# A change to a kernel

A Trainium2 kernel in raw Bass. Each change is traced through the code before it is run; then its result is given, and at the end why.

## The inputs

From the reference program:

~~~python
kernel_name = 'mk_decoder_preln_d1_seqx_r8_63ef2a'
~~~

The reference program's inputs, by name, type and shape:

~~~text
x: float32 [16, 256, 128]
ctx_1024: float32 [16, 64, 128]
mask_1x1xSxS2_ik0: int32 [1, 1, 256, 64]
L0_attn_ln_g: float32 [128]
L0_attn_ln_b: float32 [128]
L0_attn_W_in: float32 [512, 128]
L0_attn_W_x: float32 [96, 256]
L0_attn_W_dt: float32 [256, 64]
L0_attn_b_dt: float32 [256]
L0_attn_W_out: float32 [128, 256]
L0_attn_conv_w: float32 [256, 1, 4]
L0_attn_conv_b: float32 [256]
L0_attn_A_log: float32 [256, 16]
L0_attn_D_param: float32 [256]
L0_attn_alpha: float32 [1]
L0_xattn_w_q: float32 [128, 128]
L0_xattn_b_q: float32 [128]
L0_xattn_w_k: float32 [128, 128]
L0_xattn_b_k: float32 [128]
L0_xattn_w_v: float32 [128, 128]
L0_xattn_b_v: float32 [128]
L0_xattn_w_o: float32 [128, 128]
L0_xattn_b_o: float32 [128]
L0_ffn_W1: float32 [8, 128, 512]
L0_ffn_b1: float32 [8, 512]
L0_ffn_W2: float32 [8, 512, 128]
L0_ffn_b2: float32 [8, 128]
L0_ffn_Wg: float32 [128, 8]
L0_ffn_bg: float32 [8]
~~~

## The kernel

This version passes the check below. Parts that the changes do not touch are left out, as marked.

~~~python
import concourse.bass as bass
from concourse import mybir
from contextlib import ExitStack
ALU = mybir.AluOpType
ACT = mybir.ActivationFunctionType
BF16 = mybir.dt.bfloat16
F32 = mybir.dt.float32
I32 = mybir.dt.int32
U32 = mybir.dt.uint32
AX = mybir.AxisListType
P = 128
BATCH, SEQ, D = 16, 256, 128
DI, NST, DTR, TAPS = 256, 16, 64, 4
KEYS, HEADS, HD = 64, 16, 8
EXPERTS, HID = 8, 512
NB = 2
TOK = NB * SEQ
ROUNDS = BATCH // NB
DT = DI // P
NC = 4
CHUNKS = NB * NST // NC
STEPS = CHUNKS * DT
RING = 4
LAG = 2
# ... lines 25 to 29 left out
HC = HID // P
# ... lines 31 to 33 left out
class Marks:
    def __init__(self, sem, names):
        self.sem, self.names = sem, names.split()
    def at(self, name, r):
        return r * len(self.names) + self.names.index(name) + 1
    def all(self, r):
        return (r + 1) * len(self.names)
def decoder(nc, x, ctx_in, mask, ln_g, ln_b, W_in, W_x, W_dt, b_dt, W_out, conv_w, conv_b, A_log, D_param,
            alpha, w_q, b_q, w_k, b_k, w_v, b_v, w_o, b_o, W1, b1, W2, b2, Wg, bg,
            c_ident, c_center, c_mean, c_pick, c_pickmax, c_blk, c_iota, out):
    with ExitStack() as es:
        def sb(name, shape, dt=F32):
# ... lines 46 to 50 left out
        ident = sb("ident", [P, P])
        identb = sb("identb", [P, P], BF16)
        center = sb("center", [P, P])
        mean = sb("mean", [P, P])
# ... lines 55 to 60 left out
        E = sb("E", [P, NB, HP, SEQ])
        spare = E[:, :, :, :].rearrange("p b g s -> p (b g s)")
# ... lines 63 to 78 left out
        b1T = sb("b1T", [P, EXPERTS * HC])
# ... lines 80 to 93 left out
        onerow = sb("onerow", [1, P])
# ... lines 95 to 98 left out
        keep = sb("keep", [P, QT, KEYS])
        kany = sb("kany", [P, QT])
        kanyb = borrow(P, QT * P).rearrange("p (t m) -> p t m", t=QT)
# ... lines 102 to 108 stand in the diff
        xin = sb("xin", [P, TOK // P, D])
        xT = sb("xT", [P, TOK])
        sq = sb("sq", [P, TOK])
        rstd = sb("rstd", [P, TOK])
        xn = sb("xn", [P, TOK])
# ... lines 114 to 117 left out
        dtr = sb("dtr", [DTR, TOK])
# ... lines 119 to 130 left out
        yd = sb("yd", [P, DT, SEQ])
# ... lines 132 to 141 left out
        sqt = sb("sqt", [P, TOK])
        xq = sqt
        rstdt = sb("rstdt", [P, TOK])
# ... lines 145 to 148 left out
        rden = rstdt
        oT = sb("oT", [P, TOK])
        x2o = sb("x2o", [P, TOK])
# ... lines 152 to 157 stand in the diff
        lmax = sb("lmax", [P, TOK // P])
        lsum = sb("lsum", [P, TOK // P])
        top = sb("top", [P, TOK // P, 8])
        topi = sb("topi", [P, TOK // P, 8], U32)
        topf = sb("topf", [P, TOK // P, 2])
        gap = sb("gap", [P, TOK // P])
# ... lines 164 to 170 stand in the diff
        Y = ps("Y", [P, DT, SEQ])
        M = [ps("M0", [P, 512]), ps("M1", [P, 512])]
# ... lines 173 to 178 stand in the diff
        s_tc = sem("s_tc")
        s_pre = sem("s_pre")
        s_prea = sem("s_prea")
        s_pres = sem("s_pres")
        s_w1 = sem("s_w1")
        s_w2 = sem("s_w2")
        s_x = sem("s_x")
        s_c = sem("s_c")
        Ap = Marks(sem("Ap"), "tr cen1 var1 cen2 var2 cv0 cv1 rs0 rs1 wx wbc dt0 dt1")
        Aa = Marks(sem("Aa"), "xT sq1 ln1 rs1 sq2 ln2 rs2 h0 xh0 xh1 sr0 sr1 dtr S1 S2 az0 ea0 L0 S3 az1 ea1 L1")
        Av = Marks(sem("Av"), "xn h0a r1 zp0 r2 zp1")
        Ag = Marks(sem("Ag"), "xr dt0 dx0 dt1 dx1")
# ... lines 191 to 197 left out
        s_yd = sem("s_yd")
# ... lines 199 to 201 left out
        Tp = Marks(sem("Tp"), "ctr cen kv var q s0 s1 s2 s3 m st00 st01 st10 st11 o wo")
        Ta = Marks(sem("Ta"), "cT cT2 sq KT v ln rs m e00 e01 e10 e11 ld rd")
        Tv = Marks(sem("Tv"), "xq q mx0 mx1 mx2 mx3 ma mb mc md me n x2")
        Tg = Marks(sem("Tg"), "kb0 kb1")
        Fp = Marks(sem("Fp"), "cen var g x2 wT b2")
        Fa = Marks(sem("Fa"), "sq ln rs e ge wT")
        s_h = sem("s_h")
        s_hr = sem("s_hr")
        s_o = sem("s_o")
        s_ac = sem("s_ac")
        Fv = Marks(sem("Fv"), "xf mx sb x2 pe0 rs pr " + " ".join(f"{w}{t}" for w in "ti" for t in range(TOK // P))
                   + " tf gap gs w0 w1 h0 h1 g0 g1 wsel b2")
        s_x2 = sem("s_x2")
        s_x2in = [sem(f"s_x2in{q}") for q in range(2)]
        s_out = [sem(f"s_out{q}") for q in range(2)]
        xd = x.rearrange("b s d -> (b s) d")
        od = out.rearrange("b s d -> (b s) d")
# ... lines 219 to 249 left out
        def rounds(eng, body, drain):
            body(0, 0, ln=True, nxt=True, prev=False, tail=False)
            body(1, 1, ln=True, nxt=True, prev=True, tail=False)
            with eng.Fori(2, ROUNDS - 2, 2) as r:
                body(r, 0, ln=True, nxt=True, prev=True, tail=True)
# ... lines 255 to 266 stand in the diff
            body(ROUNDS - 1, 1, nxt=False)
        NTT = TOK // P
        TRIO = ((0, 1), (4, 5)), ((2, 3), (6, 7))
        def later(r, i=0, first=1):
            return not isinstance(r, int) or r > 0 or i >= first
# ... lines 272 to 274 left out
        def _(sp):
            for dst, src in loads:
                sp.dma_start(dst, src, allow_slow_non_contiguous=True).then_inc(s_w, 16)
            def load_x(r):
                if not isinstance(r, int) or r:
                    sp.wait_ge(Ap.sem, Ap.at("tr", r - 1))
                sp.dma_start(xin[:, :, :], xd[bass.ds(r * TOK, TOK), :].rearrange("(n p) d -> p n d", p=P)).then_inc(s_x, 16)
            def load_c(r):
                if not isinstance(r, int) or r:
                    sp.wait_ge(Tp.sem, Tp.at("ctr", r - 1))
                sp.dma_start(cin[:, :], cd[bass.ds(r * NB * KEYS, NB * KEYS), :]).then_inc(s_c, 16)
# ... lines 286 to 291 stand in the diff
            load_x(1)
            load_x(2)
            load_x(3)
            load_c(1)
            with sp.Fori(4, ROUNDS) as r:
                load_c(r - 2)
                store_x2(r - 4)
                load_x(r)
# ... lines 300 to 327 stand in the diff
                sp.wait_ge(s_out[q], 8 * ROUNDS)
        @block.tensor
        def _(pe):
            def mm(o, l, r_, start=True, stop=True, **kw):
                return pe.matmul(o, l, r_, start=start, stop=stop, **kw)
            pe.wait_ge(s_w, WALL)
            pe.wait_ge(s_pre, 1 + DT * TAPS)
            for i, (src, _, rows, cols) in enumerate(turns):
                if i >= 2:
                    pe.wait_ge(s_tc, i - 1)
                pe.transpose(T[i % 2][0:cols, 0:rows], src, ident[0:rows, 0:rows]).then_inc(s_tr, 1)
# ... lines 339 to 344 left out
            def turn_x(r):
                pe.wait_ge(s_x, 16 * (r + 1))
                if later(r):
                    pe.wait_ge(Av.sem, Av.all(r - 1))
                for t in range(NTT):
                    m = pe.transpose(M[1][:, t * P:(t + 1) * P], xin[:, t, :], ident[:, :])
                m.then_inc(Ap.sem, 1)
            def center_x(r, n):
                if n == 1:
                    pe.wait_ge(Aa.sem, Aa.at("xT", r))
                    mm(M[0][:, :], center[:, :], xT[:, :]).then_inc(Ap.sem, 1)
                else:
                    pe.wait_ge(Av.sem, Av.at("xn", r))
# ... lines 358 to 382 left out
                    pe.wait_ge(Aa.sem, Aa.at("dtr", r))
# ... lines 384 to 406 left out
            def mixer_out(r):
                pe.wait_ge(s_gy, 4 * (r + 1))
                for d in range(DT):
                    m = mm(T[0][:, :], woutT[:, d, :], gy[:, d, :], start=d == 0, stop=d == DT - 1)
                m.then_inc(s_wo, 1)
# ... lines 412 to 414 left out
                    pe.wait_ge(Tv.sem, Tv.at("x2", r - 1))
# ... lines 416 to 430 left out
            def queries(r):
                pe.wait_ge(Tv.sem, Tv.at("xq", r))
                mm(T[1][:, :], attT[:, 0, :], xq[:, :]).then_inc(Tp.sem, 1)
# ... lines 434 to 444 left out
            def turn_max(r):
                pe.wait_ge(Tv.sem, Tv.at("me", r))
                for i in range(NB * QT):
                    m = pe.transpose(Tb[0:96, i * P:(i + 1) * P], nm[:, i, :, :], identb[:, :])
                m.then_inc(Tp.sem, 1)
            def scores_t(r, b, g):
# ... lines 451 to 463 left out
                m.then_inc(Tp.sem, 1)
            def values(r):
                pe.wait_ge(Ta.sem, Ta.at("e11", r))
                for b in range(NB):
                    for p in range(2):
                        for to, w in ((T[0], Vg[:, b, :, :]), (T[1], None)):
                            for j in range(P // GW):
                                hp = 2 * j + p
                                m = mm(to[j * GW:(j + 1) * GW, b * SEQ:(b + 1) * SEQ], ones[:, p, :] if w is None else w[:, hp, :],
                                       E[:, b, hp, :], start=p == 0, stop=p == 1, skip_group_check=True)
                m.then_inc(Tp.sem, 1)
# ... lines 475 to 480 stand in the diff
                        scores_t(r - 2, 1, k)
                    if k == 2:
                        values(r - 2)
                    if k == 4:
                        att_out(r - 2)
# ... lines 486 to 519 left out
                if ln:
                    if k == 12:
                        turn_x(r + 2)
                    if k == 13:
                        center_x(r + 2, 1)
                    if k == 14:
# ... lines 526 to 531 stand in the diff
                variance_x(0, n)
            conv(0, 0)
            conv(0, 1)
# ... lines 535 to 546 left out
            def sums(r, q, k, prev):
                if k >= LAG and (not isinstance(r, int) or r < ROUNDS):
                    sum_states(r, q, k - LAG)
                elif k < LAG and prev:
                    sum_states(r - 1, 1 - q, k - LAG + STEPS)
            def body(r, q, ln, nxt, prev, tail):
                for k in range(STEPS):
                    if k < LAG or k % (STEPS // NB) != LAG:
                        sums(r, q, k, prev)
                        slot(r, q, k, ln, nxt, prev, tail)
                    else:
                        slot(r, q, k, ln, nxt, prev, tail)
                        sums(r, q, k, prev)
                    if k + 4 < STEPS:
# ... lines 561 to 620 stand in the diff
                        up(r, q, e + 1)
                    if nxt:
                        route_pe(r + 1, 1 - q, e)
# ... lines 624 to 628 left out
        def _(act):
            A = act.activation
            act.preload_act_table_set(EXP_LN)
            act.wait_ge(s_w, WALL)
            A(Aneg[:, :, :], alog[:, :, :], ACT.Exp).then_inc(s_prea, 1)
            for i, (src, dst, rows, cols) in enumerate(turns):
                act.wait_ge(s_tr, i + 1)
                v = T[i % 2][0:cols, 0:rows]
                if isinstance(dst, int):
                    A(wdtrT[:, dst, :], v[:, 0:DTR], ACT.Copy)
                    A(wbcT[:, dst, :, :], v[:, DTR:96].unsqueeze(1).to_broadcast([P, 3, 2 * NST]), ACT.Copy).then_inc(s_tc, 1)
                else:
                    A(dst, v, ACT.Copy).then_inc(s_tc, 1)
            def square(producer, name, r, mk, bank, to):
                act.wait_ge(producer.sem, producer.at(name, r))
                A(to[:, :], bank, ACT.Square).then_inc(mk.sem, 1)
            def inverse_root(producer, name, r, mk, ln, bank, to):
                act.wait_ge(producer.sem, producer.at(name, r))
                A(to[:, :], bank, ACT.Ln, bias=epsc[:, 0:1]).then_inc(mk.sem, 1)
                act.wait_ge(mk.sem, mk.at(ln, r))
                A(to[:, :], to[:, :], ACT.Exp, scale=-0.5).then_inc(mk.sem, 1)
            def copy_x(r):
                act.wait_ge(Ap.sem, Ap.at("tr", r))
                if not isinstance(r, int) or r:
                    act.wait_ge(Ag.sem, Ag.at("xr", r - 1))
# ... lines 654 to 706 left out
            def copy_c(r):
                act.wait_ge(Tp.sem, Tp.at("ctr", r))
                src = T[1][:, 0:P].rearrange("p (b k) -> p b k", b=NB)
                A(cT[:, :, :], src, ACT.Copy).then_inc(Ta.sem, 1)
# ... lines 711 to 713 left out
            def copy_kv(r):
                act.wait_ge(Tp.sem, Tp.at("kv", r))
                if not isinstance(r, int) or r:
                    act.wait_ge(Tg.sem, Tg.at("kb1", r - 1))
                A(KT[:, :, :], T[1][:, 0:P].rearrange("p (b k) -> p b k", b=NB), ACT.Identity, bias=bk[:, 0:1]).then_inc(Ta.sem, 1)
                if not isinstance(r, int) or r:
                    act.wait_ge(Tp.sem, Tp.at("o", r - 1))
# ... lines 721 to 727 left out
            def copy_max(r):
                act.wait_ge(Tp.sem, Tp.at("m", r))
                A(nmT[:, :], Tb[0:96, 0:NB * SEQ], ACT.Copy).then_inc(Ta.sem, 1)
            def exps(r, b, g):
                act.wait_ge(Tp.sem, Tp.at(f"st{b}{g}", r))
                for h in range(2):
                    hp = TRIO[g][h][0]
                    m = A(E[:, b, hp:hp + 2, :], T[h][:, :].rearrange("p (i s) -> p i s", i=2), ACT.Exp)
                m.then_inc(Ta.sem, 1)
            def weight_sums(r):
                act.wait_ge(Tp.sem, Tp.at("o", r))
# ... lines 739 to 744 stand in the diff
                        exps(r - 2, 1, k)
                    if k == 2:
                        weight_sums(r - 2)
                if prev:
# ... lines 749 to 772 left out
                if ln:
                    if k == 12:
                        copy_x(r + 2)
                    if k == 13:
                        square(Ap, "cen1", r + 2, Aa, M[0][:, :], sq)
                    if k == 14:
# ... lines 779 to 784 stand in the diff
                square(Ap, f"cen{n}", 0, Aa, M[0][:, :], sq)
                inverse_root(Ap, f"var{n}", 0, Aa, f"ln{n}", M[1][:, :], rstd)
            scan_input(0)
# ... lines 788 to 804 left out
            def body(r, q, ln, nxt, prev, tail):
                for k in range(STEPS):
                    more = k + 3 < STEPS
                    if more or nxt:
                        rr, qq, kk = (r, q, k + 3) if more else (r + 1, 1 - q, k + 3 - STEPS)
# ... lines 810 to 840 stand in the diff
                        relus(r, e + 1)
                    if nxt:
                        route_act(r + 1, 1 - q, e)
# ... lines 844 to 847 left out
        def _(pool):
            TT = pool.tensor_tensor
            def residual(r, q):
                pool.wait_ge(Av.sem, Av.at("xn", r))
                if not isinstance(r, int) or r >= 2:
                    pool.wait_ge(s_x1, r - 1)
                TT(xres[:, q, :], xT[:, :], xn[:, :], ALU.add).then_inc(Ag.sem, 1)
            def steps_x(r, q, d):
                pool.wait_ge(Aa.sem, Aa.at(f"L{d}", r))
                pool.wait_ge(Av.sem, Av.at(f"zp{d}", r))
                TT(dtm[:, q, d, :], dtm[:, q, d, :], soft[:, d, :], ALU.add).then_inc(Ag.sem, 1)
                pool.wait_ge(Ag.sem, Ag.at(f"dt{d}", r))
                TT(dtx[:, q, d, :], dtm[:, q, d, :], xh[:, q, d, :], ALU.mult).then_inc(Ag.sem, 1)
            def inputs(r, q, k):
# ... lines 862 to 864 left out
                if k < DT:
                    pool.wait_ge(Ag.sem, Ag.at(f"dx{d}", r))
                if later(r, k, RING):
                    pool.wait_ge(s_sc, r * STEPS + k - RING + 1)
                TT(u[:, k % RING, :, :], Bs[:, (k // 2) % 2, :, :],
                   dtx[:, q, d, b * SEQ:(b + 1) * SEQ].unsqueeze(1).to_broadcast([P, NC, SEQ]), ALU.mult).then_inc(s_u, 1)
            def gate(r, q, b):
                for d in range(DT):
# ... lines 873 to 875 left out
                    TT(gy[:, d, b * SEQ:(b + 1) * SEQ], yd[:, d, :], sres[:, q, d, b * SEQ:(b + 1) * SEQ], ALU.mult).then_inc(s_gy, 1)
            def key_blocks(r, b):
                pool.wait_ge(Ta.sem, Ta.at("KT", r))
                TT(Kbd[:, b, :, :], KT[:, b, :].unsqueeze(1).to_broadcast([P, HEADS, KEYS]),
                   blk[:, :].unsqueeze(2).to_broadcast([P, HEADS, KEYS]), ALU.mult).then_inc(Tg.sem, 1)
            def slot(r, q, k, ln, nxt, prev, tail):
                if k == 11 and (not isinstance(r, int) or r < ROUNDS):
                    gate(r, q, 0)
                if prev:
                    if k == 3:
                        gate(r - 1, 1 - q, 1)
                    if 7 <= k < 9:
                        key_blocks(r - 1, k - 7)
                if nxt:
                    if k == 5:
                        residual(r + 1, 1 - q)
                    if 10 <= k < 12:
                        steps_x(r + 1, 1 - q, k - 10)
# ... lines 894 to 899 left out
            def body(r, q, ln, nxt, prev, tail):
                for k in range(STEPS):
                    if k + 2 < STEPS:
                        inputs(r, q, k + 2)
# ... lines 904 to 910 stand in the diff
            v.memset(ones[:, :, :], 0.0).then_inc(s_pres, 1)
            v.wait_ge(s_pres, 1)
            for i in range(2):
# ... lines 914 to 920 left out
            v.memset(onerow[:, :], 1.0).then_inc(s_pre, 1)
            v.wait_ge(s_w, WALL)
            for d in range(DT):
                for k in range(TAPS):
                    v.tensor_scalar(win_tap[:, d * TAPS + k, :], win_nat[:, d, :], convw[:, d, k:k + 1], None, ALU.mult).then_inc(s_pre, 1)
# ... lines 926 to 948 left out
            def normed(r, n):
                v.wait_ge(Aa.sem, Aa.at(f"rs{n}", r))
                if n == 1:
                    v.tensor_tensor(xn[:, :], M[0][:, :], rstd[:, :], ALU.mult).then_inc(Av.sem, 1)
                else:
                    v.scalar_tensor_tensor(xn2[:, :], M[0][:, :], gv[:, 0:1], rstd[:, :], ALU.mult, ALU.mult).then_inc(Av.sem, 1)
            def rest(r, q, n):
                if n == 1:
                    v.wait_ge(Aa.sem, Aa.at("S1", r))
                    v.tensor_tensor(left[:, :], M[1][0:96, :], S[:, q, :], ALU.subtract).then_inc(Av.sem, 1)
                else:
                    v.wait_ge(Aa.sem, Aa.at("S2", r))
                    v.tensor_tensor(left[64:96, :], left[64:96, :], S[64:96, q, :], ALU.subtract).then_inc(Av.sem, 1)
            def positive(r, q, d):
                v.wait_ge(Aa.sem, Aa.at(f"az{d}", r))
                v.tensor_scalar(dtm[:, q, d, :], M[d][:, :], bdt[:, d:d + 1], 0.0, ALU.add, ALU.max).then_inc(Av.sem, 1)
            def scan(r, k):
                g = r * STEPS + k
                v.wait_ge(s_ex, g + 1)
                v.wait_ge(s_u, g + 1)
                if later(r, k, 2):
                    v.wait_ge(s_pd, g - 1)
                v.tensor_tensor_scan(hst[:, k % 2].rearrange("p n s -> p (n s)"), dA[:, k % RING].rearrange("p n s -> p (n s)"),
                                     u[:, k % RING].rearrange("p n s -> p (n s)"), 0.0, ALU.mult, ALU.add).then_inc(s_sc, 1)
            def times_c(r, k):
                g = r * STEPS + k
                v.wait_ge(s_sc, g + 1)
                v.wait_ge(s_cp, (r * CHUNKS + k // 2 + 1) * PIECES)
                if later(r, k, RING):
                    v.wait_ge(s_ns, g - RING + 1)
                v.tensor_tensor(prod[:, k % RING, :, :], hst[:, k % 2, :, :], Cs[:, (k // 2) % 2, :, :], ALU.mult).then_inc(s_pd, 1)
            def skip(r, q, b):
                v.wait_ge(s_ns, r * STEPS + 8 * (b + 1))
                if b or not isinstance(r, int) or r:
                    v.wait_ge(s_gy, r * 4 + 2 * b)
                for d in range(DT):
                    v.scalar_tensor_tensor(yd[:, d, :], xh[:, q, d, b * SEQ:(b + 1) * SEQ], dpar[:, d:d + 1], Y[:, d, :],
                                           ALU.mult, ALU.add).then_inc(s_yd, 1)
            def mixer_out(r, q):
                v.wait_ge(s_wo, r + 1)
                if later(r):
                    v.wait_ge(Tv.sem, Tv.at("x2", r - 1))
                v.scalar_tensor_tensor(x1T[:, :], T[0][:, :], alph[:, 0:1], xres[:, q, :], ALU.mult, ALU.add).then_inc(s_x1, 1)
            def att_normed(r):
                v.wait_ge(Ta.sem, Ta.at("rs", r))
                v.tensor_tensor(xq[:, :], T[0][:, :], rstdt[:, :], ALU.mult).then_inc(Tv.sem, 1)
            def queries(r):
                v.wait_ge(Tp.sem, Tp.at("q", r))
                v.scalar_tensor_tensor(qT[:, :, :], T[1][:, :].rearrange("p (b s) -> p b s", b=NB), bq[:, 0:1],
                                       KA[:, :].unsqueeze(1).to_broadcast([P, NB, SEQ]), ALU.add, ALU.mult).then_inc(Tv.sem, 1)
            def maxima(r, i):
                v.wait_ge(Tp.sem, Tp.at(f"s{i}", r))
                for h in range(2):
                    m = v.tensor_reduce(mx[:, i, h * 8:h * 8 + 8], T[h][:, :].rearrange("p (h k) -> p h k", k=KEYS), AX.X, ALU.max)
                m.then_inc(Tv.sem, 1)
            def split_max(r):
                v.wait_ge(Tv.sem, Tv.at("mx3", r))
                v.tensor_scalar(nm[:, :, 0, 0:HEADS], mx[:, :, :], -1.0, None, ALU.mult).then_inc(Tv.sem, 1)
                v.wait_ge(Tv.sem, Tv.at("ma", r))
                v.scalar_tensor_tensor(mleft[:, :, :], mx[:, :, :], -1.0, nm[:, :, 0, 0:HEADS], ALU.mult, ALU.subtract).then_inc(Tv.sem, 1)
                v.wait_ge(Tv.sem, Tv.at("mb", r))
                v.tensor_copy(nm[:, :, 1, 0:HEADS], mleft[:, :, :]).then_inc(Tv.sem, 1)
                v.wait_ge(Tv.sem, Tv.at("mc", r))
                v.tensor_tensor(mleft[:, :, :], mleft[:, :, :], nm[:, :, 1, 0:HEADS], ALU.subtract).then_inc(Tv.sem, 1)
                v.wait_ge(Tv.sem, Tv.at("md", r))
                v.tensor_copy(nm[:, :, 2, 0:HEADS], mleft[:, :, :]).then_inc(Tv.sem, 1)
            def normalise(r):
                v.wait_ge(Ta.sem, Ta.at("rd", r))
                v.tensor_tensor(oT[:, :], T[0][:, :], rden[:, :], ALU.mult).then_inc(Tv.sem, 1)
            def att_out(r):
# ... lines 1019 to 1079 stand in the diff
                    go(v.tensor_reduce(lmax[:, :], lp, AX.X, ALU.max), "mx")
                    go(v.tensor_tensor(lg[:, :, :], lp, lmax[:, :].unsqueeze(2).to_broadcast([P, NTT, EXPERTS]), ALU.subtract), "sb")
                    v.wait_ge(Fp.sem, Fp.at("x2", r))
                    if not isinstance(r, int) or r >= 2:
                        v.wait_ge(s_out[q], 8 * (r - q))
                    go(v.tensor_copy(acc[q], G[1].rearrange("p (t d) -> p t d", t=NTT)), "x2")
                if e == 3:
                    v.wait_ge(Fa.sem, Fa.at("e", r))
                    go(v.tensor_reduce(lsum[:, :], pr[:, :, :], AX.X, ALU.add), "pe0")
                    go(v.reciprocal(lsum[:, :], lsum[:, :]), "rs")
                    go(v.tensor_tensor(pr[:, :, :], pr[:, :, :], lsum[:, :].unsqueeze(2).to_broadcast([P, NTT, EXPERTS]), ALU.mult), "pr")
                    v.memset(idle[:, 0:1], 0.0)
                    for t in range(NTT):
                        v.max(top[:, t, :], pr[:, t, :]).then_inc(Fv.sem, 1)
                    v.wait_ge(Fv.sem, Fv.at(f"t{NTT - 1}", r))
                    v.memset(idle[:, 1:2], 0.0)
                    for t in range(NTT):
                        v.max_index(topi[:, t, :], top[:, t, :], pr[:, t, :]).then_inc(Fv.sem, 1)
                    v.wait_ge(Fv.sem, Fv.at(f"i{NTT - 1}", r))
                    go(v.tensor_copy(topf[:, :, :], topi[:, :, 0:2]), "tf")
                    go(v.tensor_tensor(gap[:, :], top[:, :, 1], top[:, :, 0], ALU.subtract), "gap")
                if e == 5:
                    v.wait_ge(Fa.sem, Fa.at("ge", r))
# ... lines 1103 to 1106 left out
                    for i in range(2):
                        go(v.tensor_tensor(hot[:, i, :, :], topf[:, :, i:i + 1].to_broadcast([P, NTT, EXPERTS]), ib, ALU.is_equal), f"h{i}")
                    for i in range(2):
                        go(v.tensor_tensor(hot[:, i, :, :], hot[:, i, :, :], wt[:, i, :].unsqueeze(2).to_broadcast([P, NTT, EXPERTS]), ALU.mult), f"g{i}")
                    go(v.tensor_tensor(wsel[:, q, :, :], hot[:, 0, :, :], hot[:, 1, :, :], ALU.add), "wsel")
# ... lines 1112 to 1127 stand in the diff
_INS = ['x', 'ctx_1024', 'mask_1x1xSxS2_ik0', 'L0_attn_ln_g', 'L0_attn_ln_b', 'L0_attn_W_in', 'L0_attn_W_x',
        'L0_attn_W_dt', 'L0_attn_b_dt', 'L0_attn_W_out', 'L0_attn_conv_w', 'L0_attn_conv_b', 'L0_attn_A_log',
        'L0_attn_D_param', 'L0_attn_alpha', 'L0_xattn_w_q', 'L0_xattn_b_q', 'L0_xattn_w_k', 'L0_xattn_b_k',
# ... lines 1131 to 1156 left out
~~~

## The check

Each version is built for the chip and then run in the instruction-level simulator with its race detector on. The run must end, and the outputs must be finite and agree with the reference within bounds. A version can fail by a data race, a semaphore race, a deadlock, NaN or inf, wrong values, a read of memory that it has not written, or a refusal by the build. The simulator fills memory that was never written with NaN and refuses most reads of bytes that still belong to an earlier tile.

## Change 1, to the kernel above

~~~diff
--- before.py
+++ after.py
@@ -102,7 +102,6 @@
         KA = sb("KA", [P, SEQ])
         mbias = sb("mbias", [P, QT, KEYS], BF16)
         mbias2 = sb("mbias2", [P, QT, 2, KEYS], BF16)
-        w2s = spare.rearrange("p (e j c) -> p e j c", e=EXPERTS, j=HC)
         b2s = sb("b2s", [EXPERTS, D])
         wgs = sb("wgs", [P, EXPERTS])
         bgrow = sb("bgrow", [1, EXPERTS])
@@ -152,6 +151,7 @@
         x2d = nc.dram_tensor("x2d", (ROUNDS, P, TOK), F32).ap()
         x2c = [xin[:, :, :].rearrange("p t d -> p (t d)"), xT[:, :]]
         xf = [xn2, xn]
+        w2s = u[:, :, :, :].rearrange("p a n s -> p (a n s)").rearrange("p (e j c) -> p e j c", e=EXPERTS, j=HC)
         w1s = dA[:, :, :, :].rearrange("p a n s -> p (a n s)").rearrange("p (e h) -> p e h", e=EXPERTS)
         lg = sb("lg", [P, TOK // P, EXPERTS])
         pr = sb("pr", [P, TOK // P, EXPERTS])
@@ -164,7 +164,7 @@
         wt = sb("wt", [P, 2, TOK // P])
         hot = sb("hot", [P, 2, TOK // P, EXPERTS])
         wsel = sb("wsel", [P, 2, TOK // P, EXPERTS])
-        wselT = yd[0:EXPERTS, :, :].rearrange("p d s -> p (d s)")
+        wselT = dtr[0:EXPERTS, :]
         hid = [t[:, 0:2, :, :].rearrange("p a n s -> p (a n s)").rearrange("p (j t) -> p j t", j=HC) for t in (hst, prod)]
         acc = [xres[:, i, :].rearrange("p (t d) -> p t d", d=D) for i in range(2)]
         Rp = ps("Rp", [P, SPREADS, 2, SEQ])
@@ -173,6 +173,9 @@
         T = [ps("T0", [P, 512]), ps("T1", [P, 512])]
         Hid = [M[0][:, :], M[1][:, :]] + [Rp[:, i, :, :].rearrange("p n s -> p (n s)") for i in range(2)]
         G = [t.rearrange("p n s -> p (n s)") for t in (Rp[:, 2, :, :], Y[:, :, :])]
+        Ts = [T[0][:, :], T[1][:, :]]
+        G_first = Hid_first = Hid[0:2]
+        Ts_first = Hid[2:4]
         Tb = T[0][:, :].bitcast(BF16)
         s_w = sem("s_w")
         s_tr = sem("s_tr")
@@ -255,12 +258,15 @@
                 body(r + 1, 1, ln=True, nxt=True, prev=True, tail=True)
             body(ROUNDS - 2, 0, ln=False, nxt=True, prev=True, tail=True)
             body(ROUNDS - 1, 1, ln=False, nxt=False, prev=True, tail=True)
-            for k in range(STEPS):
-                drain(ROUNDS, 0, k, ln=False, nxt=False, prev=True, tail=True)
-            for k in range(5):
-                drain(ROUNDS + 1, 1, k, ln=False, nxt=False, prev=False, tail=True)
+            for n in range(DRAIN):
+                drain(n)
+        DRAIN = STEPS + 5
+        FIRST_UNIT = DRAIN - 2 * EXPERTS - 1
+        def drain_slot(n):
+            return dict(r=ROUNDS + n // STEPS, q=n // STEPS, k=n % STEPS, ln=False, nxt=False, prev=n < STEPS, tail=True)
+        def is_last(r):
+            return isinstance(r, int) and r == ROUNDS - 1
         def expert_rounds(eng, body):
-            body(0, 0, nxt=True)
             with eng.Fori(1, ROUNDS - 1, 2) as r:
                 body(r, 1, nxt=True)
                 body(r + 1, 0, nxt=True)
@@ -286,6 +292,14 @@
             def store_x2(r):
                 sp.wait_ge(Tv.sem, Tv.all(r))
                 sp.dma_start(x2d[r, :, :] if isinstance(r, int) else x2d[bass.ds(r, 1), :, :].rearrange("o p t -> p (o t)"), x2o[:, :]).then_inc(s_x2, 16)
+            def load_x2(r, q):
+                if not isinstance(r, int) or r >= 2:
+                    sp.wait_ge(Fp.sem, Fp.at("x2", r - 2))
+                src = x2d[r, :, :] if isinstance(r, int) else x2d[bass.ds(r, 1), :, :].rearrange("o p t -> p (o t)")
+                sp.dma_start(x2c[q], src).then_inc(s_x2in[q], 16)
+            def store(r, q):
+                sp.wait_ge(s_ac, (r + 1) * EXPERTS * NTT)
+                sp.dma_start(od[bass.ds(r * TOK, TOK), :].rearrange("(n p) d -> p n d", p=P), acc[q]).then_inc(s_out[q], 16)
             sp.sem_inc(s_x2, 16)
             load_x(0)
             load_c(0)
@@ -300,28 +314,26 @@
             load_c(ROUNDS - 2)
             store_x2(ROUNDS - 4)
             load_c(ROUNDS - 1)
+            sp.wait_ge(Ag.sem, Ag.at("xr", ROUNDS - 1))
+            sp.wait_ge(Ap.sem, Ap.at("tr", ROUNDS - 1))
+            sp.wait_ge(s_x2, 16 * 3)
+            load_x2(0, 0)
+            load_x2(1, 1)
             store_x2(ROUNDS - 3)
             sp.wait_ge(s_sc, ROUNDS * STEPS)
             sp.dma_start(w1s, W1.rearrange("e c h -> c e h")).then_inc(s_w1, 16)
+            sp.dma_start(w2s, W2.rearrange("e (j p) c -> p e j c", p=P)).then_inc(s_w2, 16)
             store_x2(ROUNDS - 2)
-            sp.wait_ge(Tp.sem, Tp.at("o", ROUNDS - 1))
-            sp.dma_start(w2s[:, :, :, :], W2.rearrange("e (j p) c -> p e j c", p=P)).then_inc(s_w2, 16)
+            load_x2(2, 0)
             store_x2(ROUNDS - 1)
             sp.wait_ge(s_x2, 16 * (ROUNDS + 1))
-            def load_x2(r, q):
-                if not isinstance(r, int) or r >= 2:
-                    sp.wait_ge(Fp.sem, Fp.at("x2", r - 2))
-                src = x2d[r, :, :] if isinstance(r, int) else x2d[bass.ds(r, 1), :, :].rearrange("o p t -> p (o t)")
-                sp.dma_start(x2c[q], src).then_inc(s_x2in[q], 16)
-            def store(r, q):
-                sp.wait_ge(s_ac, (r + 1) * EXPERTS * NTT)
-                sp.dma_start(od[bass.ds(r * TOK, TOK), :].rearrange("(n p) d -> p n d", p=P), acc[q]).then_inc(s_out[q], 16)
-            load_x2(0, 0)
-            load_x2(1, 1)
-            with sp.Fori(0, ROUNDS // 2 - 1) as h:
-                for q in range(2):
-                    load_x2(2 * h + 2 + q, q)
-                    store(2 * h + q, q)
+            store(0, 0)
+            with sp.Fori(1, ROUNDS - 3, 2) as r:
+                for i in range(2):
+                    load_x2(r + 2 + i, (1, 0)[i])
+                    store(r + i, (1, 0)[i])
+            load_x2(ROUNDS - 1, 1)
+            store(ROUNDS - 3, 1)
             store(ROUNDS - 2, 0)
             store(ROUNDS - 1, 1)
             for q in range(2):
@@ -475,6 +487,51 @@
             def att_out(r):
                 pe.wait_ge(Tv.sem, Tv.at("n", r))
                 mm(T[1][:, :], attT[:, 3, :], oT[:, :]).then_inc(Tp.sem, 1)
+            def route_pe(r, q, e, G=G):
+                if e == 0:
+                    if later(r):
+                        pe.wait_ge(Fv.sem, Fv.at("b2", r - 1))
+                    pe.wait_ge(s_x2in[q], 8 * (r - q) + 16)
+                    mm(G[1], center[:, :], x2c[q]).then_inc(Fp.sem, 1)
+                if e == 1:
+                    pe.wait_ge(Fa.sem, Fa.at("sq", r))
+                    mm(G[0], mean[:, :], sqt[:, :]).then_inc(Fp.sem, 1)
+                if e == 2:
+                    pe.wait_ge(Fv.sem, Fv.at("xf", r))
+                    for t in range(NTT):
+                        o = G[0][:, t * EXPERTS:(t + 1) * EXPERTS]
+                        mm(o, xf[q][:, t * P:(t + 1) * P], wgs[:, :], stop=False)
+                        m = mm(o, onerow[:, :], bgrow[:, :], start=False)
+                    m.then_inc(Fp.sem, 1)
+                    for t in range(NTT):
+                        m = pe.transpose(G[1][:, t * P:(t + 1) * P], x2c[q][:, t * P:(t + 1) * P], ident[:, :])
+                    m.then_inc(Fp.sem, 1)
+                if e == 6:
+                    pe.wait_ge(Fv.sem, Fv.at("wsel", r))
+                    for t in range(NTT):
+                        m = pe.transpose(G[0][0:EXPERTS, t * P:(t + 1) * P], wsel[:, q, t, :], ident[:, :])
+                    m.then_inc(Fp.sem, 1)
+                if e == 7:
+                    pe.wait_ge(Fa.sem, Fa.at("wT", r))
+                    pe.wait_ge(Fv.sem, Fv.at("x2", r))
+                    for t in range(NTT):
+                        m = mm(G[1][:, t * P:(t + 1) * P], wselT[:, t * P:(t + 1) * P], b2s[:, :])
+                    m.then_inc(Fp.sem, 1)
+            def up(r, q, e, Hid=Hid):
+                for j in range(HC):
+                    i = e * HC + j
+                    if later(r, i, len(Hid)):
+                        pe.wait_ge(s_hr, r * EXPERTS * HC + i - len(Hid) + 1)
+                    mm(Hid[i % len(Hid)], w1s[:, e, j * P:(j + 1) * P], xf[q][:, :]).then_inc(s_h, 1)
+            def down(r, q, e, Ts=Ts):
+                pe.wait_ge(s_hr, r * EXPERTS * HC + (e + 1) * HC)
+                if e >= 2 or not isinstance(r, int) or r:
+                    pe.wait_ge(s_ac, (r * EXPERTS + e - 1) * NTT)
+                for t in range(NTT):
+                    for j in range(HC):
+                        m = mm(Ts[e % 2][:, t * P:(t + 1) * P], hid[e % 2][:, j, t * P:(t + 1) * P], w2s[:, e, j, :],
+                               start=j == 0, stop=j == HC - 1)
+                m.then_inc(s_o, 1)
             def slot(r, q, k, ln, nxt, prev, tail):
                 if tail:
                     if k < 2:
@@ -526,6 +583,12 @@
                         variance_x(r + 2, 1)
                     if k == 15:
                         center_x(r + 2, 2)
+                if is_last(r):
+                    if k == 0:
+                        pe.wait_ge(Aa.sem, Aa.all(r))
+                        pe.wait_ge(Av.sem, Av.all(r))
+                    if k % 2:
+                        route_pe(0, 0, k // 2, G_first)
             turn_x(0)
             for n in (1, 2):
                 center_x(0, n)
@@ -561,60 +624,32 @@
                         spread(r, q, k // 2 + 2, k % 2)
                     elif nxt:
                         spread(r + 1, 1 - q, k // 2 + 2 - CHUNKS, k % 2)
-            def drain(r, q, k, ln, nxt, prev, tail):
-                sums(r, q, k, prev)
-                slot(r, q, k, ln, nxt, prev, tail)
+            def unit(m):
+                if m == 0:
+                    pe.wait_ge(Fv.sem, Fv.at("b2", 0))
+                    pe.wait_ge(s_w1, 16)
+                    up(0, 0, 0, Hid_first)
+                elif m % 2:
+                    if m == 1:
+                        pe.wait_ge(s_yd, ROUNDS * 4)
+                    if m // 2 + 1 < EXPERTS:
+                        up(0, 0, m // 2 + 1, Hid_first)
+                    route_pe(1, 1, m // 2)
+                else:
+                    if m == 2:
+                        pe.wait_ge(s_w2, 16)
+                    down(0, 0, m // 2 - 1, Ts_first)
+            def drain(n):
+                if n < LAG:
+                    sums(ROUNDS, 0, n, True)
+                slot(**drain_slot(n))
+                if n >= FIRST_UNIT:
+                    unit(n - FIRST_UNIT)
             rounds(pe, body, drain)
-            def route_pe(r, q, e):
-                if e == 0:
-                    if not isinstance(r, int) or r:
-                        pe.wait_ge(Fv.sem, Fv.at("b2", r - 1))
-                    pe.wait_ge(s_x2in[q], 8 * (r - q) + 16)
-                    mm(G[1], center[:, :], x2c[q]).then_inc(Fp.sem, 1)
-                if e == 1:
-                    pe.wait_ge(Fa.sem, Fa.at("sq", r))
-                    mm(G[0], mean[:, :], sqt[:, :]).then_inc(Fp.sem, 1)
-                if e == 2:
-                    pe.wait_ge(Fv.sem, Fv.at("xf", r))
-                    for t in range(NTT):
-                        o = G[0][:, t * EXPERTS:(t + 1) * EXPERTS]
-                        mm(o, xf[q][:, t * P:(t + 1) * P], wgs[:, :], stop=False)
-                        m = mm(o, onerow[:, :], bgrow[:, :], start=False)
-                    m.then_inc(Fp.sem, 1)
-                    for t in range(NTT):
-                        m = pe.transpose(G[1][:, t * P:(t + 1) * P], x2c[q][:, t * P:(t + 1) * P], ident[:, :])
-                    m.then_inc(Fp.sem, 1)
-                if e == 6:
-                    pe.wait_ge(Fv.sem, Fv.at("wsel", r))
-                    for t in range(NTT):
-                        m = pe.transpose(G[0][0:EXPERTS, t * P:(t + 1) * P], wsel[:, q, t, :], ident[:, :])
-                    m.then_inc(Fp.sem, 1)
-                if e == 7:
-                    pe.wait_ge(Fa.sem, Fa.at("wT", r))
-                    pe.wait_ge(Fv.sem, Fv.at("x2", r))
-                    for t in range(NTT):
-                        m = mm(G[1][:, t * P:(t + 1) * P], wselT[:, t * P:(t + 1) * P], b2s[:, :])
-                    m.then_inc(Fp.sem, 1)
-            for e in range(EXPERTS):
-                route_pe(0, 0, e)
-            def up(r, q, e):
-                for j in range(HC):
-                    i = e * HC + j
-                    if i >= 4 or not isinstance(r, int) or r:
-                        pe.wait_ge(s_hr, r * EXPERTS * HC + i - 3)
-                    mm(Hid[i % 4], w1s[:, e, j * P:(j + 1) * P], xf[q][:, :]).then_inc(s_h, 1)
-            def down(r, q, e):
-                pe.wait_ge(s_hr, r * EXPERTS * HC + (e + 1) * HC)
-                if e >= 2 or not isinstance(r, int) or r:
-                    pe.wait_ge(s_ac, (r * EXPERTS + e - 1) * NTT)
-                for t in range(NTT):
-                    for j in range(HC):
-                        m = mm(T[e % 2][:, t * P:(t + 1) * P], hid[e % 2][:, j, t * P:(t + 1) * P], w2s[:, e, j, :],
-                               start=j == 0, stop=j == HC - 1)
-                m.then_inc(s_o, 1)
-            pe.wait_ge(s_w1, 16)
-            up(0, 0, 0)
-            pe.wait_ge(s_w2, 16)
+            pe.wait_ge(s_hr, EXPERTS * HC)
+            pe.wait_ge(s_ac, EXPERTS * NTT)
+            pe.wait_ge(Tv.sem, Tv.all(ROUNDS - 1))
+            up(1, 1, 0)
             def expert_body(r, q, nxt):
                 for e in range(EXPERTS):
                     if e + 1 < EXPERTS:
@@ -739,6 +774,27 @@
                 A(rden[:, :], T[1][:, :], ACT.Ln).then_inc(Ta.sem, 1)
                 act.wait_ge(Ta.sem, Ta.at("ld", r))
                 A(rden[:, :], rden[:, :], ACT.Exp, scale=-1.0).then_inc(Ta.sem, 1)
+            def route_act(r, q, e, G=G):
+                if e == 0:
+                    square(Fp, "cen", r, Fa, G[1], sq)
+                if e == 1:
+                    inverse_root(Fp, "var", r, Fa, "ln", G[0], rstd)
+                if e == 3:
+                    act.wait_ge(Fv.sem, Fv.at("sb", r))
+                    A(pr[:, :, :], lg[:, :, :], ACT.Exp).then_inc(Fa.sem, 1)
+                if e == 4:
+                    act.wait_ge(Fv.sem, Fv.at("gap", r))
+                    A(wt[:, 1, :], gap[:, :], ACT.Exp).then_inc(Fa.sem, 1)
+                if e == 6:
+                    act.wait_ge(Fp.sem, Fp.at("wT", r))
+                    A(wselT[:, :], G[0][0:EXPERTS, :], ACT.Copy).then_inc(Fa.sem, 1)
+            def relus(r, e, Hid=Hid):
+                for j in range(HC):
+                    i = e * HC + j
+                    act.wait_ge(s_h, r * EXPERTS * HC + i + 1)
+                    if j == 0 and (e >= 2 or not isinstance(r, int) or r):
+                        act.wait_ge(s_o, r * EXPERTS + e - 1)
+                    A(hid[e % 2][:, j, :], Hid[i % len(Hid)], ACT.Relu, bias=b1T[:, i:i + 1]).then_inc(s_hr, 1)
             def slot(r, q, k, ln, nxt, prev, tail):
                 if tail:
                     if k < 2:
@@ -779,6 +835,8 @@
                         inverse_root(Ap, "var1", r + 2, Aa, "ln1", M[1][:, :], rstd)
                     if k == 15:
                         square(Ap, "cen2", r + 2, Aa, M[0][:, :], sq)
+                if is_last(r) and k % 2:
+                    route_act(0, 0, k // 2, G_first)
             act.wait_ge(s_pre, NPRE + 1)
             copy_x(0)
             for n in (1, 2):
@@ -810,31 +868,17 @@
                         copy_spread(rr, kk // 2, kk % 2)
                         decays(rr, qq, kk)
                     slot(r, q, k, ln, nxt, prev, tail)
-            rounds(act, body, slot)
-            def route_act(r, q, e):
-                if e == 0:
-                    square(Fp, "cen", r, Fa, G[1], sqt)
-                if e == 1:
-                    inverse_root(Fp, "var", r, Fa, "ln", G[0], rstdt)
-                if e == 3:
-                    act.wait_ge(Fv.sem, Fv.at("sb", r))
-                    A(pr[:, :, :], lg[:, :, :], ACT.Exp).then_inc(Fa.sem, 1)
-                if e == 4:
-                    act.wait_ge(Fv.sem, Fv.at("gap", r))
-                    A(wt[:, 1, :], gap[:, :], ACT.Exp).then_inc(Fa.sem, 1)
-                if e == 6:
-                    act.wait_ge(Fp.sem, Fp.at("wT", r))
-                    A(wselT[:, :], G[0][0:EXPERTS, :], ACT.Copy).then_inc(Fa.sem, 1)
-            for e in range(EXPERTS):
-                route_act(0, 0, e)
-            def relus(r, e):
-                for j in range(HC):
-                    i = e * HC + j
-                    act.wait_ge(s_h, r * EXPERTS * HC + i + 1)
-                    if j == 0 and (e >= 2 or not isinstance(r, int) or r):
-                        act.wait_ge(s_o, r * EXPERTS + e - 1)
-                    A(hid[e % 2][:, j, :], Hid[i % 4], ACT.Relu, bias=b1T[:, i:i + 1]).then_inc(s_hr, 1)
-            relus(0, 0)
+            def drain(n):
+                slot(**drain_slot(n))
+                m = n - FIRST_UNIT
+                if m == 0:
+                    relus(0, 0, Hid_first)
+                elif m > 0 and m % 2:
+                    if m // 2 + 1 < EXPERTS:
+                        relus(0, m // 2 + 1, Hid_first)
+                    route_act(1, 1, m // 2)
+            rounds(act, body, drain)
+            relus(1, 0)
             def expert_body(r, q, nxt):
                 for e in range(EXPERTS):
                     if e + 1 < EXPERTS:
@@ -904,7 +948,7 @@
                     elif nxt:
                         inputs(r + 1, 1 - q, k + 2 - STEPS)
                     slot(r, q, k, ln, nxt, prev, tail)
-            rounds(pool, body, slot)
+            rounds(pool, body, lambda n: slot(**drain_slot(n)))
         @block.vector
         def _(v):
             v.memset(Vg[:, :, :, :], 0.0)
@@ -1019,61 +1063,13 @@
                 v.wait_ge(Tp.sem, Tp.at("wo", r))
                 v.wait_ge(s_x2, 16 * (r + 1))
                 v.scalar_tensor_tensor(x2o[:, :], T[1][:, :], bo[:, 0:1], x1T[:, :], ALU.add, ALU.add).then_inc(Tv.sem, 1)
-            def slot(r, q, k, ln, nxt, prev, tail):
-                if k == 10 and (not isinstance(r, int) or r < ROUNDS):
-                    skip(r, q, 0)
-                if tail:
-                    if k == 3:
-                        normalise(r - 2)
-                    if k == 4:
-                        att_out(r - 2)
-                if prev:
-                    if k == 2:
-                        skip(r - 1, 1 - q, 1)
-                    if k == 4:
-                        mixer_out(r - 1, 1 - q)
-                    if k == 8:
-                        att_normed(r - 1)
-                        queries(r - 1)
-                    if 9 <= k < 13:
-                        maxima(r - 1, k - 9)
-                    if k == 12:
-                        split_max(r - 1)
-                if nxt:
-                    if k == 1:
-                        normed(r + 1, 2)
-                    if k == 9:
-                        rest(r + 1, 1 - q, 1)
-                        positive(r + 1, 1 - q, 0)
-                    if k == 10:
-                        rest(r + 1, 1 - q, 2)
-                        positive(r + 1, 1 - q, 1)
-                if ln and k == 15:
-                    normed(r + 2, 1)
-            normed(0, 1)
-            normed(0, 2)
-            rest(0, 0, 1)
-            positive(0, 0, 0)
-            rest(0, 0, 2)
-            positive(0, 0, 1)
-            scan(0, 0)
-            normed(1, 1)
-            def body(r, q, ln, nxt, prev, tail):
-                for k in range(STEPS):
-                    if k + 1 < STEPS:
-                        scan(r, k + 1)
-                    elif nxt:
-                        scan(r + 1, 0)
-                    times_c(r, k)
-                    slot(r, q, k, ln, nxt, prev, tail)
-            rounds(v, body, slot)
-            def route(r, q, e):
+            def route(r, q, e, G=G):
                 def go(ins, name):
                     ins.then_inc(Fv.sem, 1)
                     v.wait_ge(Fv.sem, Fv.at(name, r))
                 if e == 1:
                     v.wait_ge(Fa.sem, Fa.at("rs", r))
-                    v.tensor_tensor(xf[q][:, :], G[1], rstdt[:, :], ALU.mult).then_inc(Fv.sem, 1)
+                    v.tensor_tensor(xf[q][:, :], G[1], rstd[:, :], ALU.mult).then_inc(Fv.sem, 1)
                 if e == 2:
                     v.wait_ge(Fp.sem, Fp.at("g", r))
                     lp = G[0][:, 0:NTT * EXPERTS].rearrange("p (t e) -> p t e", t=NTT)
@@ -1112,16 +1108,72 @@
                 if e == 7:
                     v.wait_ge(Fp.sem, Fp.at("b2", r))
                     go(v.tensor_tensor(acc[q], acc[q], G[1].rearrange("p (t d) -> p t d", t=NTT), ALU.add), "b2")
-            for e in range(EXPERTS):
-                route(0, 0, e)
+            def add(r, q, e, Ts=Ts):
+                v.wait_ge(s_o, r * EXPERTS + e + 1)
+                if e:
+                    v.wait_ge(s_ac, (r * EXPERTS + e) * NTT)
+                for t in range(NTT):
+                    v.scalar_tensor_tensor(acc[q][:, t, :], Ts[e % 2][:, t * P:(t + 1) * P], wsel[:, q, t, e:e + 1], acc[q][:, t, :],
+                                           ALU.mult, ALU.add).then_inc(s_ac, 1)
+            def slot(r, q, k, ln, nxt, prev, tail):
+                if k == 10 and (not isinstance(r, int) or r < ROUNDS):
+                    skip(r, q, 0)
+                if tail:
+                    if k == 3:
+                        normalise(r - 2)
+                    if k == 4:
+                        att_out(r - 2)
+                if prev:
+                    if k == 2:
+                        skip(r - 1, 1 - q, 1)
+                    if k == 4:
+                        mixer_out(r - 1, 1 - q)
+                    if k == 8:
+                        att_normed(r - 1)
+                        queries(r - 1)
+                    if 9 <= k < 13:
+                        maxima(r - 1, k - 9)
+                    if k == 12:
+                        split_max(r - 1)
+                if nxt:
+                    if k == 1:
+                        normed(r + 1, 2)
+                    if k == 9:
+                        rest(r + 1, 1 - q, 1)
+                        positive(r + 1, 1 - q, 0)
+                    if k == 10:
+                        rest(r + 1, 1 - q, 2)
+                        positive(r + 1, 1 - q, 1)
+                if ln and k == 15:
+                    normed(r + 2, 1)
+                if is_last(r) and k % 2:
+                    route(0, 0, k // 2, G_first)
+            normed(0, 1)
+            normed(0, 2)
+            rest(0, 0, 1)
+            positive(0, 0, 0)
+            rest(0, 0, 2)
+            positive(0, 0, 1)
+            scan(0, 0)
+            normed(1, 1)
+            def body(r, q, ln, nxt, prev, tail):
+                for k in range(STEPS):
+                    if k + 1 < STEPS:
+                        scan(r, k + 1)
+                    elif nxt:
+                        scan(r + 1, 0)
+                    times_c(r, k)
+                    slot(r, q, k, ln, nxt, prev, tail)
+            def drain(n):
+                slot(**drain_slot(n))
+                m = n - FIRST_UNIT
+                if m > 0 and m % 2 == 0:
+                    add(0, 0, m // 2 - 1, Ts_first)
+                    route(1, 1, m // 2 - 1)
+            rounds(v, body, drain)
             def expert_body(r, q, nxt):
                 for e in range(EXPERTS):
-                    v.wait_ge(s_o, r * EXPERTS + e + 1)
-                    if e:
-                        v.wait_ge(s_ac, (r * EXPERTS + e) * NTT)
-                    for t in range(NTT):
-                        v.scalar_tensor_tensor(acc[q][:, t, :], T[e % 2][:, t * P:(t + 1) * P], wsel[:, q, t, e:e + 1], acc[q][:, t, :],
-                                               ALU.mult, ALU.add).then_inc(s_ac, 1)
+                    add(r, q, e)
                     if nxt:
                         route(r + 1, 1 - q, e)
             expert_rounds(v, expert_body)
~~~

### Trace

1. Diff in order.
- `w2s` moves from `spare` (the `E` buffer) to a view of `u`.
- `wselT` moves from `yd` to `dtr[0:EXPERTS, :]`.
- `Ts`, `G_first`, `Hid_first` and `Ts_first` are new names for PSUM banks.
- `rounds` drains 21 slots through `drain(n)`. FIRST_UNIT = 21 - 16 - 1 = 4. `expert_rounds` loses body 0.
- SP: `load_x2(0)` and `load_x2(1)` come early, w2 loads after the last scan, and the store loop is reshaped.
- PE: `route_pe`, `up` and `down` move up. Route 0 runs in the odd k of round 7. `unit(m)` runs in the drain.
- Act: `route_act` writes `sq` and `rstd` in place of `sqt` and `rstdt`. `relus` takes a bank list.
- Pool: only the drain form changes.
- DVE: `route` reads `rstd`. `add` is factored out. Route 0 runs in round 7, and adds plus route 1 run in the drain.

2. `w2s` in `u`. The view needs 8*4*128 = 4096 elements per partition, and `u` has 4*4*256 = 4096. The load follows `sp.wait_ge(s_sc, ROUNDS * STEPS)`, which is 128, so every scan has finished reading `u`. Each scan waited `s_u`, so the pool's writes are finished too. `down` for expert 0 comes at m = 2 behind `pe.wait_ge(s_w2, 16)`. Closed.

3. `wselT` in `dtr`. The rows are [8, 512] and `dtr` is [64, 512]. At k = 0 of round 7 the PE waits `Aa.all(7)` and `Av.all(7)`. Its dt matmuls for round 7 precede the Act and DVE marks az1 and zp1, so their reads of `dtr` are over. The first write of `wselT` is Act at k = 13, after `Fp.at("wT", 0)`. Closed.

4. x2 loads. `x2c[0]` is `xin` and `x2c[1]` is `xT`. SP waits Ag "xr" for round 7 (the pool's last read of `xT`) and Ap "tr" for round 7 (the PE's last read of `xin`). Is x2d of rounds 0 and 1 in DRAM? `s_x2` starts at 16, and 16*3 = 48 means two complete stores if no third is in flight. Earlier stores up to round 4 have been issued, so could later ones fill the count? `att_out(r)` waits `s_x2 >= 16*(r+1)` before it increments Tv "x2", and `store_x2(r)` waits that mark, so each store is issued after the previous one landed. Closed.

5. The square and its mean. Act: `square(Fp, "cen", r, Fa, G[1], sq)` writes `sq`. PE at e == 1: `pe.wait_ge(Fa.sem, Fa.at("sq", r))`, then `mm(G[0], mean[:, :], sqt[:, :])`. Are the two names the same bytes? No: `sq = sb("sq", [P, TOK])` and `sqt = sb("sqt", [P, TOK])` are separate, and `xq = sqt`. The PE therefore takes the mean of whatever attention left in `sqt`, not of the squares just made. The semaphore value is right but the buffer is not.

6. Round 0 with this read. It comes at round 7, k = 3. The last completed writer of `sqt` is `att_normed(5)` in round 6, k = 8, which wrote `xq`. The read is ordered after that write, because the PE waited `Tv.at("xq", 5)` before its q matmul. The next write is the attention square of round 6, in round 7. It needs a Tp "cen" mark that the PE makes after x1T, which DVE produces at k = 4. Matmuls finish in program order by the Trainium skill's TensorE page, so this read is over by then. There is no race here, but the values are wrong: `xq` is centred and normalised, so its mean over D is about 0 and Ln sees roughly `epsc`. `rstd` comes out as about 1/sqrt(eps), finite but far from the reference. The gates and the experts' inputs of batch group 0 are then wrong.

7. Round 1 with this read. `route_pe(1, 1, 1)` runs in `unit(3)`, n = 3 + 4 = 7, after `slot(**drain_slot(7))`. Attention for round 7 is live in the same slots (prev is true for n < 16). At n = 8 DVE executes `att_normed(7)`: `v.wait_ge(Ta.sem, Ta.at("rs", 7))`, then a write of `xq`, that is `sqt`. Does anything hold that write until the PE's route read is done?

8. DVE's waits before it are `Ta rs(7)` and, at n = 6, `add(0,0,0)` on `s_o >= 1`, plus `route(1,1,0)`, which does nothing. `s_o` 1 comes from `down` at m = 2, earlier than m = 3 on the PE. `Ta rs(7)` comes from Act after the PE's Tp "var"(7). The PE slot that issues Tp "var" is in the left-out lines. The printed order gives bounds: Tp is "ctr cen kv var q", DVE's x1T is at k = 4, the pool needs KT at k = 7, and DVE needs rs at k = 8. In the mixer, variance and inverse root share one k (k = 14). That places var at k = 6 or 7, before `unit(3)` in PE order.

9. Could the expert chain order them instead? In `unit(3)` the PE first does `up(0,0,2,Hid_first)`. With two banks, i = 10 needs `s_hr >= 9`, so relu i = 8 is needed, and Act issues it at n = 7 after its slot. If Act's "rs"(7) lies in slot 7 or before, the PE reads `sqt` after rs(7) was issued, just when DVE is free to write `xq`. The PE's next wait on Tv "xq" is at `queries(7)`, after the read. Act's `Fp.at("var", 1)` wait is in `route_act(1,1,1)`, also after its slot 7. No semaphore orders the PE read against the DVE write: an unordered read and write of the same SBUF bytes. Only an rs(7) placed in Act's slot 8, or a var placed in the PE's slot 8, would close it, and the printed schedule makes both unlikely.

10. Remaining `rstd`. Act writes `rstd` and DVE `route` reads `rstd`, a matching pair. The mixer's last `rstd` read is `normed(7, 2)`, in round 6. Closed.

11. Banks in the drain. `Hid_first` is M[0] and M[1], whose mixer use for round 7 has ended. `Ts_first` is `Rp` slices 0 and 1. Spreads end with round 7, and times_c reads SBUF `Cs`. `G[1]` is `Y`: the PE waits `s_yd >= 32` at m = 1 before `route_pe(1,1,0)`, and 8 rounds * 4 skips = 32. Closed.

12. `hid` is `hst` and `prod`. relus(0,0) writes `hst` at n = 4 after `s_h` 1. The PE's `sums` at n < 2 waited for the last products, so the scans and times_c are over. relus(0,1) writes `prod` behind PE matmuls issued after those sums. Closed.

13. Leaving the drain. The PE waits `s_hr >= 32`, `s_ac >= 32` and Tv.all(7) before `up(1,1,0)`. With expert e = 7, the last unit is m = 16 at n = 20, and `add(0,0,7)` comes at n = 20 too, giving 8*4 = 32. No cycle appears.

14. Weighing. The read of `sqt` where `sq` was written gives wrong values on every schedule, which a comparison at the end would show. The same read at drain slot 7 has no order against DVE's `xq` write of round 7, and the race detector meets that during the run, before any comparison. The race depends on a left-out slot that the printed neighbours place at k = 6 or 7. The forecast is a data race first, with wrong values as the alternative.

Verdict before the run: it fails with a data race (chance of passing: 3 in 100).

### Result

The version deadlocked.

~~~text
DeadlockException: Deadlock detected!
simulate(): machine quiescent with 43 timeline(s) still parked — deadlock:
  core 0 I-149: parked on SemWait { wait: SyncWait { sync_type: semaphore, id: 125, ant_name: Some("Tp"), wait_mode: sem_ge_imm, wait_value: Some(97), wait_reg: None }, receive_overhead_ns: 0 }
  core 0 I-2370: parked on SemWait { wait: SyncWait { sync_type: semaphore, id: 137, ant_name: Some("s_x2in0"), wait_mode: sem_ge_imm, wait_value: Some(16), wait_reg: None }, receive_overhead_ns: 29 }
  core 0 I-5776: parked on SemWait { wait: SyncWait { sync_type: semaphore, id: 129, ant_name: Some("Fp"), wait_mode: sem_ge_imm, wait_value: Some(1), wait_reg: None }, receive_overhead_ns: 8 }
[cut]
~~~

## Trying a fix

The message, which is cut, parks three waits. Tp has 16 marks, so 97 is "ctr" of round 6: SP stands in `load_c(ROUNDS - 1)`. The wait for 16 on s_x2in0 is the PE's in `route_pe(0, 0, 0, G_first)`, at k = 1 of round 7; Fp 1 is the square on Act. The change put that PE wait inside round 7 but issues `load_x2(0, 0)` after `load_c(ROUNDS - 1)`. The PE likely makes ctr(6) later in round 7 than k = 1, which closes a cycle. The repair must issue the x2 loads before SP waits for ctr(6); their own waits are met by rounds 5 and 6, so moving `load_c` below them suffices. Step 5's `sqt` read is a second fault and becomes `sq`.

~~~diff
--- before.py
+++ after.py
@@ -314,5 +314,4 @@
             load_c(ROUNDS - 2)
             store_x2(ROUNDS - 4)
-            load_c(ROUNDS - 1)
             sp.wait_ge(Ag.sem, Ag.at("xr", ROUNDS - 1))
             sp.wait_ge(Ap.sem, Ap.at("tr", ROUNDS - 1))
@@ -320,4 +319,5 @@
             load_x2(0, 0)
             load_x2(1, 1)
+            load_c(ROUNDS - 1)
             store_x2(ROUNDS - 3)
             sp.wait_ge(s_sc, ROUNDS * STEPS)
@@ -496,5 +496,5 @@
                 if e == 1:
                     pe.wait_ge(Fa.sem, Fa.at("sq", r))
-                    mm(G[0], mean[:, :], sqt[:, :]).then_inc(Fp.sem, 1)
+                    mm(G[0], mean[:, :], sq[:, :]).then_inc(Fp.sem, 1)
                 if e == 2:
                     pe.wait_ge(Fv.sem, Fv.at("xf", r))
~~~

The pool makes xr(7) at k = 5 of round 6 and the PE makes tr(7) in round 5, so both x2 loads go out before round 7 needs them, and `load_c(7)` still precedes its use in the drain. Reading `sq` matches the Act's write and leaves `sqt` to attention. The remaining risk is a cycle or race among the drain units and left-out attention slots, which the deadlock would have hidden; the printed waits show none, so a pass is likely. Chance of passing: 84 in 100.

The patched version passed the check.

The pass confirms that the moved `load_c` ends the deadlock; reading `sq` was not tested alone, and the patched version was not run on a chip. The patch cures both faults, gives up no part of the change and adds no wait. The cause calls ctr(6) "likely" later than k = 1; the order of the names in `Tp` settles it. The same order puts ctr(7) behind wo(6), which the PE gives in drain slot 4; the call that uses `load_c(7)` is itself left out. The message counts 43 parked timelines, of which three are printed. Issuing the loads above `store_x2(ROUNDS - 4)` could also serve.

## Why change 1 failed

The deciding rule is program order: each queue takes its waits in order, so SP issues nothing behind an unmet wait. `Tp` counts in name order, so ctr of round 6 follows wo of round 5, which the PE gives at k == 4 of round 7 through `att_out(r - 2)`. Before the change, route 0 ran after the drain, and SP could wait for that mark first. A chip would hang too; the Trainium skill's page on debugging hangs lists an unsatisfiable set of waits as a cause.

For the `sqt` read the rule is that a semaphore orders two engines but does not tie the reader to the writer's buffer.

The trace in hindsight. Step 4 failed. It checked what `load_x2(0, 0)` needs and whether x2d was in DRAM, but not the wait just ahead on the same queue: `sp.wait_ge(Tp.sem, Tp.at("ctr", r - 1))` in `load_c(ROUNDS - 1)`. Step 1 called the loads "early" without placing them against the PE's new wait at k = 1. Step 13 looked for a cycle only when leaving the drain.

Steps 5 and 6 found a real second fault, `sqt` read where `sq` was written. It is at k = 3, after the park, so the failing run never met it, and the patched version does not have it. The race of steps 7 to 9 was never reached in a run, and step 14 wrongly expected the detector to meet it first. Step 11's "4 skips" a round are four `s_yd` increments from two `skip` calls.

To carry over. When a DMA is moved earlier so that another engine can consume it sooner, list every wait ahead of it on the issuing queue. For each, check that its increment needs nothing that comes after the consumer's new wait, on the consumer's own engine or through another; a semaphore's order of marks can date an increment whose call is not printed.
